# A change to a kernel

A Trainium2 kernel in Tile for eight cores. Each change is traced through the code before it is run; then its result is given, and at the end why.

## The inputs

From the reference program:

~~~python
kernel_name = 'mk_macaron_d1_jaxref_r8_ad4abf'
_drawn_inputs = setup_float32
def setup_float32(seed: int=0):
    np.random.seed(seed)
    _w = jnp.asarray
    def _L0_attn_setup():
        import jax, jax.numpy as jnp
        import numpy as np
        B, N, D = (4, 512, 128)
        EPS = 1e-05
        key = jax.random.key(0)
        kx, kq, kk, kv, ka, kg, ko = jax.random.split(key, 7)
        s = D ** (-0.5)
        return {'x': jax.random.normal(kx, (B, N, D), dtype=jnp.float32), 'gamma': jnp.ones((D,), dtype=jnp.float32), 'wq': jax.random.normal(kq, (D, D), dtype=jnp.float32) * s, 'wk': jax.random.normal(kk, (D, D), dtype=jnp.float32) * s, 'wv': jax.random.normal(kv, (D, D), dtype=jnp.float32) * s, 'wa': jax.random.normal(ka, (D, 2 * D), dtype=jnp.float32) * s, 'wg': jax.random.normal(kg, (D, D), dtype=jnp.float32) * s, 'wo': jax.random.normal(ko, (D, D), dtype=jnp.float32) * s}
    _L0_attn_in = _L0_attn_setup()
    def _L0_ffn_setup():
        import jax, jax.numpy as jnp
        import numpy as np
        B, S, D, E, H = (2, 128, 128, 16, 256)
        TOP_K = 2
        TEMP = 1.0
        key = jax.random.key(0)
        ks = jax.random.split(key, 4)
        sc_d = 1.0 / np.sqrt(D)
        sc_h = 1.0 / np.sqrt(H)
        return {'x': jax.random.normal(ks[0], (B, S, D), dtype=jnp.float32), 'Wr': jax.random.normal(ks[1], (D, E), dtype=jnp.float32) * sc_d, 'br': jnp.zeros((E,), dtype=jnp.float32), 'W1': jax.random.normal(ks[2], (E, D, H), dtype=jnp.float32) * sc_d, 'b1': jnp.zeros((E, H), dtype=jnp.float32), 'W2': jax.random.normal(ks[3], (E, H, D), dtype=jnp.float32) * sc_h, 'b2': jnp.zeros((E, D), dtype=jnp.float32)}
    _L0_ffn_in = _L0_ffn_setup()
    _d = {'L0_attn_x': _L0_attn_in['x'], 'L0_attn_gamma': _L0_attn_in['gamma'], 'L0_attn_wq': _L0_attn_in['wq'], 'L0_attn_wk': _L0_attn_in['wk'], 'L0_attn_wv': _L0_attn_in['wv'], 'L0_attn_wa': _L0_attn_in['wa'], 'L0_attn_wg': _L0_attn_in['wg'], 'L0_attn_wo': _L0_attn_in['wo'], 'L0_ffn_Wr': _L0_ffn_in['Wr'], 'L0_ffn_br': _L0_ffn_in['br'], 'L0_ffn_W1': _L0_ffn_in['W1'], 'L0_ffn_b1': _L0_ffn_in['b1'], 'L0_ffn_W2': _L0_ffn_in['W2'], 'L0_ffn_b2': _L0_ffn_in['b2']}
    _x0 = _d['L0_attn_x']
    _d['L0_attn_x'] = jax.random.normal(jax.random.fold_in(jax.random.key(0), 1), (32, 256, 128), dtype=_x0.dtype)
    del _x0
    return _d
def setup_float32(seed=0):
    import zlib
    import numpy as np
    out = dict(_drawn_inputs(seed))
    spreads = {'L0_attn_gamma': (1.0, 0.2),
     'L0_ffn_br': (0.0, 0.1),
     'L0_ffn_b1': (0.0, 0.1),
     'L0_ffn_b2': (0.0, 0.1)}
    factors = {}
    for name, (base, spread) in spreads.items():
        noise = np.random.default_rng([zlib.crc32(name.encode()), seed]).standard_normal(out[name].shape)
        drawn = base * np.exp(spread * noise) if base else spread * noise
        out[name] = jnp.asarray(drawn.astype(out[name].dtype))
    for name, factor in factors.items():
        out[name] = (out[name] * factor).astype(out[name].dtype)
    return out
def setup_inputs():
    return {k: jnp.asarray(v).astype(jnp.bfloat16) for k, v in setup_float32(0).items()}
~~~

## The kernel

This version passes the check below.

~~~python
import math
import concourse.bass as bass
import concourse.tile as tile
from concourse import mybir
from concourse.kernels.custom_comms.mesh import tile_mesh_allgather_device
F32 = mybir.dt.float32
BF = mybir.dt.bfloat16
I32 = mybir.dt.int32
U32 = mybir.dt.uint32
ACT = mybir.ActivationFunctionType
OP = mybir.AluOpType
ET = mybir.EngineType
D = 128
E = 16
NU = 4
T = 256
NT = T // 128
NP = E // 2
ALPHA = 0.25
def input_shard_spec():
    return {"L0_attn_x": (("core_a", "core_b", "hbm"), None, None)}
def kernel(tc, ins, outs):
    nc = tc.nc
    x_in = ins["L0_attn_x"]
    out = outs[0]
    V, S, G, PE = nc.vector, nc.scalar, nc.gpsimd, nc.tensor
    from contextlib import ExitStack
    with ExitStack() as ctx:
        const = ctx.enter_context(tc.sbuf_pool(name="const", bufs=1))
        work = ctx.enter_context(tc.sbuf_pool(name="work", bufs=1))
        hpool = ctx.enter_context(tc.sbuf_pool(name="hpool", bufs=9))
        dram = ctx.enter_context(tc.tile_pool(name="dram", bufs=1, space=bass.MemoryType.DRAM))
        ph = ctx.enter_context(tc.psum_pool(name="ph", bufs=2))
        py = ctx.enter_context(tc.psum_pool(name="py", bufs=1))
        pm = ctx.enter_context(tc.psum_pool(name="pm", bufs=1))
        xtok = const.tile([128, NU, NT, D], BF, name="xtok")
        xflat = x_in[:, :, :].flatten().rearrange("(u p t d) -> p u t d", u=NU, p=128, t=NT)
        W1r = const.tile([128, E, 256], BF, name="W1r")
        W1 = const.tile([128, E, 256], BF, name="W1")
        W2 = const.tile([128, E * 2, D], BF, name="W2")
        w1v = ins["L0_ffn_W1"][:, :, :].rearrange("e d h -> d e h")
        w2v = ins["L0_ffn_W2"][:, :, :].rearrange("e (c h) o -> h (e c) o", c=2)
        wr_t = const.tile([128, E], BF, name="wr_t")
        br_t = const.tile([128, E], BF, name="br_t")
        b1_t = const.tile([1, E * 256], BF, name="b1_t")
        b2_t = const.tile([E, D], BF, name="b2_t")
        wa_raw = const.tile([128, 6, D], BF, name="wa_raw")
        wo_raw = const.tile([128, D], BF, name="wo_raw")
        gam = const.tile([128, 1], BF, name="gam")
        nc.sync.dma_start(out=xtok[:, 0], in_=xflat[:, 0])
        nc.scalar.dma_start(out=wr_t[:], in_=ins["L0_ffn_Wr"][:, :])
        nc.sync.dma_start(out=W1r[:, 0:4], in_=w1v[:, 0:4])
        nc.scalar.dma_start(out=b1_t[:], in_=ins["L0_ffn_b1"][:, :].rearrange("e h -> (e h)").unsqueeze(0))
        nc.scalar.dma_start(out=br_t[:], in_=ins["L0_ffn_br"][:].unsqueeze(0).to_broadcast([128, E]))
        nc.sync.dma_start(out=W1r[:, 4:10], in_=w1v[:, 4:10])
        nc.sync.dma_start(out=xtok[:, 1:4], in_=xflat[:, 1:4])
        nc.sync.dma_start(out=W1r[:, 10:16], in_=w1v[:, 10:16])
        nc.scalar.dma_start(out=b2_t[:], in_=ins["L0_ffn_b2"][:, :])
        nc.sync.dma_start(out=W2[:, 0:8], in_=w2v[:, 0:8])
        nc.sync.dma_start(out=W2[:, 8:20], in_=w2v[:, 8:20])
        nc.sync.dma_start(out=W2[:, 20:32], in_=w2v[:, 20:32])
        for i, nm in enumerate(("wq", "wk", "wv", "wg")):
            nc.sync.dma_start(out=wa_raw[:, i], in_=ins["L0_attn_" + nm][:, :])
        nc.sync.dma_start(out=wa_raw[:, 4:6], in_=ins["L0_attn_wa"][:, :].rearrange("d (c o) -> d c o", c=2))
        nc.sync.dma_start(out=wo_raw[:], in_=ins["L0_attn_wo"][:, :])
        nc.sync.dma_start(out=gam[:], in_=ins["L0_attn_gamma"][:].unsqueeze(1))
        S.preload_act_table_set("gelu_and_others")
        ident = const.tile([128, 128], BF, name="ident")
        onesb = const.tile([128, 128], BF, name="onesb")
        V.memset(onesb[:], 1.0)
        G.affine_select(out=ident[:], in_=onesb[:], compare_op=OP.is_equal, fill=0.0, base=0,
                        pattern=[[-1, 128]], channel_multiplier=1)
        idx_t = const.tile([128, E], F32, name="idx_t")
        G.iota(idx_t[:], pattern=[[1, E]], base=0, channel_multiplier=0, allow_small_or_imprecise_dtypes=True)
        o128 = const.tile([128, 1], BF, name="o128")
        V.memset(o128[:], 1.0 / 128)
        mhalf = const.tile([128, NT], F32, name="mhalf")
        V.memset(mhalf[:], -0.5)
        halfpi = const.tile([128, 1], F32, name="halfpi")
        V.memset(halfpi[:], math.pi / 2)
        inva = const.tile([1, 128], BF, name="inva")
        V.memset(inva[:], 1.0 / (128 * ALPHA))
        Cm = const.tile([128, 128], BF, name="Cm")
        V.tensor_scalar(out=Cm[:], in0=ident[:], scalar1=-1.0 / 128, scalar2=None, op0=OP.add)
        brp = const.tile([128, E], F32, name="brp")
        G.tensor_scalar(out=brp[:], in0=idx_t[:], scalar1=-2e-6, scalar2=None, op0=OP.mult)
        G.tensor_tensor(out=brp[:], in0=brp[:], in1=br_t[:], op=OP.add)
        wc32 = const.tile([128, E], F32, name="wc32")
        wchi = const.tile([128, E], BF, name="wchi")
        wclo = const.tile([128, E], BF, name="wclo")
        wa = const.tile([128, 6, D], BF, name="wa")
        wo = const.tile([128, D], BF, name="wo")
        gam32 = const.tile([128, 1], F32, name="gam32")
        scr = dram.tile([2, NU, E, T], BF, name="scr")
        free = ["pm0", "pm1", "pm2"]
        uid = [0]
        def acq():
            while not free:
                yield
            return free.pop(0)
        def ps(slot, shape, dt=F32):
            uid[0] += 1
            return pm.tile(shape, dt, name=f"{slot}_{uid[0]}", tag=slot)
        def wt(nm, u, dt=F32, shape=None):
            uid[0] += 1
            return work.tile(shape or [128, T], dt, name=f"{nm}_{u}_{uid[0]}", tag=f"{nm}{u}")
        def prep_attn():
            G.tensor_copy(out=gam32[:], in_=gam[:])
            G.tensor_scalar(out=wa[:], in0=wa_raw[:], scalar1=gam32[:], scalar2=None, op0=OP.mult)
            G.tensor_scalar(out=wo[:], in0=wo_raw[:], scalar1=0.5, scalar2=None, op0=OP.mult)
        def prep_router():
            s = free.pop(0)
            pwc = ps(s, [128, E])
            PE.matmul(pwc[:], lhsT=Cm[:], rhs=wr_t[:], start=True, stop=True)
            V.tensor_copy(out=wc32[:], in_=pwc[:])
            free.append(s)
            V.tensor_copy(out=wchi[:], in_=wc32[:])
            V.tensor_tensor(out=wclo[:], in0=wc32[:], in1=wchi[:], op=OP.subtract)
        def fold_w1(g):
            s = yield from acq()
            pw = ps(s, [128, 2, 256])
            pwf = pw[:].rearrange("p e h -> p (e h)")
            PE.matmul(pwf, lhsT=Cm[:], rhs=W1r[:, 2 * g:2 * g + 2].rearrange("p e h -> p (e h)"), start=True, stop=False)
            PE.matmul(pwf, lhsT=inva[:], rhs=b1_t[:, 512 * g:512 * g + 512], start=False, stop=True)
            yield
            S.copy(out=W1[:, 2 * g:2 * g + 2], in_=pw[:])
            free.append(s)
        def center(xb, u):
            s = yield from acq()
            pc = ps(s, [128, T])
            PE.matmul(pc[:], lhsT=Cm[:], rhs=xb, start=True, stop=True)
            yield
            xcb = wt("xcb", u, BF)
            S.copy(out=xcb[:], in_=pc[:])
            free.append(s)
            yield
            sq = wt("sq", u, BF)
            V.tensor_tensor(out=sq[:], in0=xcb[:], in1=xcb[:], op=OP.mult)
            yield
            return xcb, sq
        def spread(scale, xcb, u):
            dg = wt("dg", u, BF, [128, NT, 128])
            for t in range(NT):
                V.tensor_scalar(out=dg[:, t], in0=ident[:], scalar1=scale[:, t:t + 1], scalar2=None, op0=OP.mult)
            yield
            s = yield from acq()
            pb = ps(s, [128, T])
            PE.matmul(pb[:], lhsT=onesb[:], rhs=dg[:].rearrange("p t k -> p (t k)"), start=True, stop=True)
            yield
            xn = wt("xn", u, BF)
            V.tensor_tensor(out=xn[:], in0=xcb[:], in1=pb[:], op=OP.mult)
            free.append(s)
            return xn
        ready = {}
        def moe_pre(u, layer, xT, xhi):
            xcb, sq = yield from center(xhi, u)
            s = yield from acq()
            pst = ps(s, [128, NT, 32])
            for t in range(NT):
                cs = slice(128 * t, 128 * t + 128)
                if layer == 1:
                    PE.matmul(pst[:, t, :E], lhsT=xhi[:, cs], rhs=wchi[:], start=True, stop=False)
                    PE.matmul(pst[:, t, :E], lhsT=xhi[:, cs], rhs=wclo[:], start=False, stop=True)
                else:
                    PE.matmul(pst[:, t, :E], lhsT=xT[:, cs], rhs=wc32[:], start=True, stop=True)
                PE.matmul(pst[:, t, E:E + 1], lhsT=sq[:, cs], rhs=o128[:], start=True, stop=True)
            yield
            pss = wt("pss", u, F32, [128, NT, E + 1])
            V.tensor_copy(out=pss[:], in_=pst[:, :, :E + 1])
            free.append(s)
            ve = wt("ve", u, F32, [128, NT])
            V.tensor_scalar(out=ve[:], in0=pss[:, :, E], scalar1=1e-5, scalar2=None, op0=OP.add)
            yield
            rs = wt("rs", u, F32, [128, NT])
            G.tensor_tensor(out=rs[:], in0=ve[:], in1=mhalf[:], op=OP.pow)
            yield
            xn0 = yield from spread(rs, xcb, u)
            xn = wt("xs", u, BF)
            V.tensor_scalar(out=xn[:], in0=xn0[:], scalar1=ALPHA, scalar2=None, op0=OP.add)
            ready[(layer, u)] = xn
            yield
            bc = lambda a: a.unsqueeze(2).to_broadcast([128, NT, E])
            lg = wt("lg", u, F32, [128, NT, E])
            V.tensor_tensor(out=lg[:], in0=pss[:, :, :E], in1=bc(rs[:]), op=OP.mult)
            V.tensor_tensor(out=lg[:], in0=lg[:], in1=brp[:].unsqueeze(1).to_broadcast([128, NT, E]), op=OP.add)
            t8 = wt("t8", u, F32, [128, NT, 8])
            for t in range(NT):
                V.max(out=t8[:, t], in_=lg[:, t])
            yield
            dl = wt("dl", u, F32, [128, NT])
            V.tensor_tensor(out=dl[:], in0=t8[:, :, 0], in1=t8[:, :, 1], op=OP.subtract)
            c1 = wt("c1", u, F32, [128, NT, E])
            c2 = wt("c2", u, F32, [128, NT, E])
            V.tensor_tensor(out=c1[:], in0=lg[:], in1=bc(t8[:, :, 0]), op=OP.is_ge)
            V.tensor_tensor(out=c2[:], in0=lg[:], in1=bc(t8[:, :, 1]), op=OP.is_ge)
            yield
            th = wt("th", u, F32, [128, NT])
            S.activation(out=th[:], in_=dl[:], func=ACT.Tanh, scale=0.5)
            yield
            w2h = wt("w2h", u, F32, [128, NT])
            V.tensor_scalar(out=w2h[:], in0=th[:], scalar1=-0.5, scalar2=0.5, op0=OP.mult, op1=OP.add)
            V.tensor_tensor(out=c1[:], in0=c1[:], in1=bc(th[:]), op=OP.mult)
            V.tensor_tensor(out=c1[:], in0=c1[:], in1=bc(w2h[:]), op=OP.add)
            cb = wt("cb", u, BF, [128, NT, E])
            V.tensor_tensor(out=cb[:], in0=c1[:], in1=c2[:], op=OP.mult)
            yield
            s = yield from acq()
            pct = ps(s, [E, T], BF)
            for t in range(NT):
                PE.transpose(pct[:, 128 * t:128 * t + 128], cb[:, t], ident[:])
            yield
            cT = wt("cT", u, BF, [E, T])
            V.tensor_copy(out=cT[:], in_=pct[:])
            free.append(s)
            nc.sync.dma_start(out=scr[layer // 2, u], in_=cT[:])
            B = wt("B", u, BF, [128, E, T])
            for q in range(2):
                es = slice(8 * q, 8 * q + 8)
                nc.sync.dma_start(out=B[:, es], in_=scr[layer // 2, u, es].unsqueeze(0).to_broadcast([128, 8, T]))
            ready[(layer, u, "B")] = (cT, B)
        xTs = {}
        def pre1(u):
            s = yield from acq()
            pt = ps(s, [128, NT, 128], BF)
            for t in range(NT):
                PE.transpose(pt[:, t], xtok[:, u, t], ident[:])
            yield
            xT = wt("xT", u, BF)
            V.tensor_copy(out=xT[:].rearrange("d (p t) -> d t p", t=NT), in_=pt[:])
            free.append(s)
            xTs[u] = xT
            yield
            yield from moe_pre(u, 1, xT[:], xT[:])
        def chain(u, x1):
            xhi = wt("xh2", u, BF)
            V.tensor_copy(out=xhi[:], in_=x1[:])
            yield
            xcb, sq = yield from center(xhi[:], u)
            s = yield from acq()
            pst = ps(s, [128, NT])
            for t in range(NT):
                PE.matmul(pst[:, t:t + 1], lhsT=sq[:, 128 * t:128 * t + 128], rhs=o128[:], start=True, stop=True)
            yield
            ve = wt("ve", u, F32, [128, NT])
            V.tensor_scalar(out=ve[:], in0=pst[:], scalar1=1.0 + 1e-5 / 128, scalar2=1e-10 / 128, op0=OP.mult, op1=OP.add)
            free.append(s)
            yield
            sc = wt("rs", u, F32, [128, NT])
            G.tensor_tensor(out=sc[:], in0=ve[:], in1=mhalf[:], op=OP.pow)
            yield
            xr = yield from spread(sc, xcb, u)
            yield
            s = yield from acq()
            paa = ps(s, [128, 2, T])
            for i in range(2):
                PE.matmul(paa[:, i], lhsT=wa[:, 4 + i], rhs=xr[:], start=True, stop=True)
            yield
            aa = wt("aa", u, F32, [128, 2, T])
            S.copy(out=aa[:], in_=paa[:])
            free.append(s)
            s = yield from acq()
            pkv = ps(s, [128, 2, T])
            for i in range(2):
                PE.matmul(pkv[:, i], lhsT=wa[:, 1 + i], rhs=xr[:], start=True, stop=True)
            yield
            ar, ai = aa[:, 0], aa[:, 1]
            s2 = wt("s2", u, F32, [128, 2, T])
            G.tensor_tensor(out=s2[:], in0=aa[:], in1=aa[:], op=OP.mult)
            ks = wt("ks", u, BF)
            S.copy(out=ks[:], in_=pkv[:, 0])
            yield
            kv = wt("kv", u, BF)
            V.tensor_tensor(out=kv[:], in0=ks[:], in1=pkv[:, 1], op=OP.mult)
            free.append(s)
            s = yield from acq()
            pqg = ps(s, [128, 2, T])
            PE.matmul(pqg[:, 0], lhsT=wa[:, 0], rhs=xr[:], start=True, stop=True)
            PE.matmul(pqg[:, 1], lhsT=wa[:, 3], rhs=xr[:], start=True, stop=True)
            yield
            r2 = wt("r2", u)
            V.scalar_tensor_tensor(out=r2[:], in0=s2[:, 0], scalar=1e-30, in1=s2[:, 1], op0=OP.add, op1=OP.add)
            tg = wt("tg", u)
            S.activation(out=tg[:], in_=pqg[:, 1], func=ACT.Tanh, scale=0.5)
            yi = wt("yi", u)
            V.tensor_scalar(out=yi[:].bitcast(U32), in0=r2[:].bitcast(U32), scalar1=-0.5, scalar2=1597463007.0,
                            op0=OP.mult, op1=OP.add)
            yield
            qg = wt("qg", u, BF)
            V.scalar_tensor_tensor(out=qg[:], in0=tg[:], scalar=1.0, in1=pqg[:, 1], op0=OP.add, op1=OP.mult)
            V.tensor_tensor(out=qg[:], in0=qg[:], in1=pqg[:, 0], op=OP.mult)
            free.append(s)
            na = wt("na", u)
            for it in range(2):
                G.tensor_tensor(out=na[:], in0=yi[:], in1=yi[:], op=OP.mult)
                G.tensor_tensor(out=na[:], in0=na[:], in1=r2[:], op=OP.mult)
                yield
                V.scalar_tensor_tensor(out=na[:], in0=na[:], scalar=-3.0, in1=yi[:], op0=OP.add, op1=OP.mult)
                V.tensor_scalar(out=yi[:], in0=na[:], scalar1=-0.5, scalar2=None, op0=OP.mult)
                yield
            r = wt("r", u)
            G.tensor_tensor(out=r[:], in0=yi[:], in1=r2[:], op=OP.mult)
            yield
            yield
            den = wt("tg", u)
            V.scalar_tensor_tensor(out=den[:].bitcast(U32), in0=ar.bitcast(U32), scalar=0x80000000,
                                   in1=r[:].bitcast(U32), op0=OP.bitwise_and, op1=OP.bitwise_or)
            V.tensor_tensor(out=den[:], in0=den[:], in1=ar, op=OP.add)
            tm = wt("tm", u)
            S.activation(out=tm[:], in_=r[:], func=ACT.Tanh, scale=0.5)
            yield
            rec = wt("rec", u)
            V.reciprocal(out=rec[:], in_=den[:])
            V.tensor_tensor(out=rec[:], in0=rec[:], in1=ai, op=OP.mult)
            m = wt("m", u)
            V.tensor_scalar(out=m[:], in0=den[:], scalar1=0.0, scalar2=math.pi / 2, op0=OP.is_lt, op1=OP.mult)
            mag = tm
            G.tensor_scalar(out=mag[:], in0=tm[:], scalar1=0.5, scalar2=0.5, op0=OP.mult, op1=OP.add)
            yield
            at = wt("r", u)
            S.activation(out=at[:], in_=rec[:], func=ACT.Arctan)
            ph_ = wt("yi", u)
            V.tensor_tensor_scan(out=ph_[:], data0=at[:], data1=m[:], initial=0.0, op0=OP.add, op1=OP.add)
            f = wt("na", u)
            ki = wt("rec", u, I32)
            V.tensor_scalar(out=ki[:], in0=ph_[:], scalar1=1.0 / math.pi, scalar2=None, op0=OP.mult)
            V.scalar_tensor_tensor(out=f[:], in0=ki[:], scalar=-math.pi, in1=ph_[:], op0=OP.mult, op1=OP.add)
            af = wt("r2", u)
            V.tensor_scalar(out=af[:].bitcast(U32), in0=f[:].bitcast(U32), scalar1=0x7FFFFFFF, scalar2=None, op0=OP.bitwise_and)
            sn, cn = wt("sn", u, BF), wt("cn", u, BF)
            S.activation(out=sn[:], in_=f[:], func=ACT.Sin, scale=1.9999)
            S.activation(out=cn[:], in_=af[:], func=ACT.Sin, scale=-1.9999, bias=halfpi[:])
            yield
            wre, wim = wt("wre", u, BF), wt("wim", u, BF)
            V.tensor_tensor(out=wim[:], in0=kv[:], in1=sn[:], op=OP.mult)
            V.tensor_tensor(out=wre[:], in0=kv[:], in1=cn[:], op=OP.mult)
            zr, zi = wt("zr", u, BF), wt("zi", u, BF)
            V.tensor_tensor_scan(out=zi[:], data0=mag[:], data1=wim[:], initial=0.0, op0=OP.mult, op1=OP.add)
            V.tensor_tensor_scan(out=zr[:], data0=mag[:], data1=wre[:], initial=0.0, op0=OP.mult, op1=OP.add)
            yield
            V.tensor_tensor(out=zi[:], in0=zi[:], in1=sn[:], op=OP.mult)
            V.tensor_tensor(out=zr[:], in0=zr[:], in1=cn[:], op=OP.mult)
            V.tensor_tensor(out=zr[:], in0=zr[:], in1=zi[:], op=OP.add)
            V.tensor_tensor(out=zr[:], in0=zr[:], in1=qg[:], op=OP.mult)
            yield
            s = yield from acq()
            po = ps(s, [128, T])
            PE.matmul(po[:], lhsT=wo[:], rhs=zr[:], start=True, stop=True)
            yield
            x2 = wt("x2", u)
            V.tensor_tensor(out=x2[:], in0=x1[:], in1=po[:], op=OP.add)
            free.append(s)
            xh3 = wt("xh3", u, BF)
            V.tensor_copy(out=xh3[:], in_=x2[:])
            x2s[u] = x2
            yield
            yield from moe_pre(u, 3, x2[:], xh3[:])
        x2s = {}
        def post3(u, y):
            x3 = wt("x3", u, BF)
            V.scalar_tensor_tensor(out=x3[:], in0=y[:], scalar=0.5, in1=x2s[u][:], op0=OP.mult, op1=OP.add)
            s = yield from acq()
            pt = ps(s, [128, NT, 128], BF)
            xv = x3[:].rearrange("d (p t) -> d t p", t=NT)
            for t in range(NT):
                PE.transpose(pt[:, t], xv[:, t], ident[:])
            if u < NU - 1:
                yield
            mine = wt("mine", u, BF, [128, NT * D])
            S.copy(out=mine[:], in_=pt[:].rearrange("p t d -> p (t d)"))
            free.append(s)
            every = const.tile([128, 8, NT * D], BF, name=f"every{u}", tag=f"every{u % 2}")
            tile_mesh_allgather_device(tc, every[:], mine[:], "R p f -> S p R f", replica_groups=[list(range(8))])
            ov = out[:, :, :].flatten().rearrange("(r u p f) -> u p r f", r=8, u=NU, p=128)
            nc.sync.dma_start(out=ov[u], in_=every[:])
        side = []
        def tick():
            for g in list(side):
                try:
                    next(g)
                except StopIteration:
                    side.remove(g)
        pairs = [(l, u, q) for l in (1, 3) for u in range(NU) for q in range(NP)]
        ht, hst, yt = {}, {}, {}
        def do_w1(k):
            l, u, q = pairs[k]
            while (l, u) not in ready:
                tick()
            xn = ready[(l, u)]
            hp = ph.tile([128, 2, 2, T], F32, name=f"hp{k}", tag="hp")
            for j in range(2):
                for c in range(2):
                    PE.matmul(hp[:, j, c], lhsT=W1[:, 2 * q + j, 128 * c:128 * c + 128], rhs=xn[:], start=True, stop=True)
            h = hpool.tile([128, 2, 2, T], BF, name=f"h{k}", tag="h")
            S.activation(out=h[:], in_=hp[:], func=ACT.Gelu)
            ht[k] = h
        def do_hs(k):
            l, u, q = pairs[k]
            while (l, u, "B") not in ready:
                tick()
            cT, B = ready[(l, u, "B")]
            hs = hpool.tile([128, 2, 2, T], BF, name=f"hs{k}", tag="hs", bufs=4)
            eng = V
            eng.tensor_tensor(out=hs[:], in0=ht.pop(k)[:], in1=B[:, 2 * q:2 * q + 2].unsqueeze(2).to_broadcast([128, 2, 2, T]), op=OP.mult)
            hst[k] = hs
        def do_w2(k):
            l, u, q = pairs[k]
            cT, B = ready[(l, u, "B")]
            xn = ready[(l, u)]
            hs = hst.pop(k)
            if q == 0:
                yt[(l, u)] = py.tile([128, T], F32, name=f"y{l}{u}", tag="py")
                PE.matmul(yt[(l, u)][:], lhsT=Cm[:], rhs=xn[:], start=True, stop=False)
                PE.matmul(yt[(l, u)][:], lhsT=b2_t[:], rhs=cT[:], start=False, stop=False)
            y = yt[(l, u)]
            for j in range(2):
                for c in range(2):
                    PE.matmul(y[:], lhsT=W2[:, 4 * q + 2 * j + c], rhs=hs[:, j, c], start=False,
                              stop=(q == NP - 1 and j == 1 and c == 1))
            if q == NP - 1:
                if l == 1:
                    x1 = wt("x1", u)
                    V.scalar_tensor_tensor(out=x1[:], in0=y[:], scalar=0.5, in1=xTs[u][:], op0=OP.mult, op1=OP.add)
                    side.append(chain(u, x1))
                else:
                    side.append(post3(u, y))
        def folds():
            for g in range(NP):
                yield from fold_w1(g)
        side.append(pre1(0))
        tick()
        prep_router()
        tick()
        tick()
        tick()
        tick()
        side.append(folds())
        for i in range(4):
            tick()
        side.append(pre1(1))
        while (1, 0) not in ready:
            tick()
        prep_attn()
        nh = nw = 0
        N = len(pairs)
        for k in range(N + 12):
            if k < N:
                do_w1(k)
                tick()
            if k == 2:
                side.append(pre1(2))
            if k == 6:
                side.append(pre1(3))
            lag = max(1, 6 - max(0, k - 6)) if k < N else 0
            n = 0
            while nh < N and nh <= min(k - lag, N - 1) and n < 2:
                do_hs(nh)
                nh += 1
                n += 1
            while nw < min(nh - (1 if nh < N else 0), N):
                do_w2(nw)
                nw += 1
            tick()
        while side:
            tick()
~~~

## The check

Each version is built for the chip and then run in the instruction-level simulator with its race detector on. The run must end, and the outputs must be finite and agree with the reference within bounds. A version can fail by a data race, a semaphore race, a deadlock, NaN or inf, wrong values, a read of memory that it has not written, or a refusal by the build. The simulator fills memory that was never written with NaN and refuses most reads of bytes that still belong to an earlier tile. Tile gives a tile its slot at its first write; tiles of one tag take their slots in the order in which the code first writes them, while other ready work may be reordered; a deadlock over slots is found when the kernel is built.

## Change 1, to the kernel above

~~~diff
--- before.py
+++ after.py
@@ -135,13 +135,13 @@
             free.append(s)
             yield
             sq = wt("sq", u, BF)
-            V.tensor_tensor(out=sq[:], in0=xcb[:], in1=xcb[:], op=OP.mult)
+            G.tensor_tensor(out=sq[:], in0=xcb[:], in1=xcb[:], op=OP.mult)
             yield
             return xcb, sq
         def spread(scale, xcb, u):
             dg = wt("dg", u, BF, [128, NT, 128])
             for t in range(NT):
-                V.tensor_scalar(out=dg[:, t], in0=ident[:], scalar1=scale[:, t:t + 1], scalar2=None, op0=OP.mult)
+                G.tensor_scalar(out=dg[:, t], in0=ident[:], scalar1=scale[:, t:t + 1], scalar2=None, op0=OP.mult)
             yield
             s = yield from acq()
             pb = ps(s, [128, T])
@@ -181,28 +181,28 @@
             yield
             bc = lambda a: a.unsqueeze(2).to_broadcast([128, NT, E])
             lg = wt("lg", u, F32, [128, NT, E])
-            V.tensor_tensor(out=lg[:], in0=pss[:, :, :E], in1=bc(rs[:]), op=OP.mult)
-            V.tensor_tensor(out=lg[:], in0=lg[:], in1=brp[:].unsqueeze(1).to_broadcast([128, NT, E]), op=OP.add)
+            G.tensor_tensor(out=lg[:], in0=pss[:, :, :E], in1=bc(rs[:]), op=OP.mult)
+            G.tensor_tensor(out=lg[:], in0=lg[:], in1=brp[:].unsqueeze(1).to_broadcast([128, NT, E]), op=OP.add)
             t8 = wt("t8", u, F32, [128, NT, 8])
             for t in range(NT):
                 V.max(out=t8[:, t], in_=lg[:, t])
             yield
             dl = wt("dl", u, F32, [128, NT])
-            V.tensor_tensor(out=dl[:], in0=t8[:, :, 0], in1=t8[:, :, 1], op=OP.subtract)
+            G.tensor_tensor(out=dl[:], in0=t8[:, :, 0], in1=t8[:, :, 1], op=OP.subtract)
             c1 = wt("c1", u, F32, [128, NT, E])
             c2 = wt("c2", u, F32, [128, NT, E])
-            V.tensor_tensor(out=c1[:], in0=lg[:], in1=bc(t8[:, :, 0]), op=OP.is_ge)
-            V.tensor_tensor(out=c2[:], in0=lg[:], in1=bc(t8[:, :, 1]), op=OP.is_ge)
+            G.tensor_tensor(out=c1[:], in0=lg[:], in1=bc(t8[:, :, 0]), op=OP.is_ge)
+            G.tensor_tensor(out=c2[:], in0=lg[:], in1=bc(t8[:, :, 1]), op=OP.is_ge)
             yield
             th = wt("th", u, F32, [128, NT])
             S.activation(out=th[:], in_=dl[:], func=ACT.Tanh, scale=0.5)
             yield
             w2h = wt("w2h", u, F32, [128, NT])
-            V.tensor_scalar(out=w2h[:], in0=th[:], scalar1=-0.5, scalar2=0.5, op0=OP.mult, op1=OP.add)
-            V.tensor_tensor(out=c1[:], in0=c1[:], in1=bc(th[:]), op=OP.mult)
-            V.tensor_tensor(out=c1[:], in0=c1[:], in1=bc(w2h[:]), op=OP.add)
+            G.tensor_scalar(out=w2h[:], in0=th[:], scalar1=-0.5, scalar2=0.5, op0=OP.mult, op1=OP.add)
+            G.tensor_tensor(out=c1[:], in0=c1[:], in1=bc(th[:]), op=OP.mult)
+            G.tensor_tensor(out=c1[:], in0=c1[:], in1=bc(w2h[:]), op=OP.add)
             cb = wt("cb", u, BF, [128, NT, E])
-            V.tensor_tensor(out=cb[:], in0=c1[:], in1=c2[:], op=OP.mult)
+            G.tensor_tensor(out=cb[:], in0=c1[:], in1=c2[:], op=OP.mult)
             yield
             s = yield from acq()
             pct = ps(s, [E, T], BF)
@@ -233,7 +233,7 @@
             yield from moe_pre(u, 1, xT[:], xT[:])
         def chain(u, x1):
             xhi = wt("xh2", u, BF)
-            V.tensor_copy(out=xhi[:], in_=x1[:])
+            G.tensor_copy(out=xhi[:], in_=x1[:])
             yield
             xcb, sq = yield from center(xhi[:], u)
             s = yield from acq()
@@ -294,8 +294,8 @@
                 G.tensor_tensor(out=na[:], in0=yi[:], in1=yi[:], op=OP.mult)
                 G.tensor_tensor(out=na[:], in0=na[:], in1=r2[:], op=OP.mult)
                 yield
-                V.scalar_tensor_tensor(out=na[:], in0=na[:], scalar=-3.0, in1=yi[:], op0=OP.add, op1=OP.mult)
-                V.tensor_scalar(out=yi[:], in0=na[:], scalar1=-0.5, scalar2=None, op0=OP.mult)
+                G.tensor_scalar(out=na[:], in0=na[:], scalar1=-0.5, scalar2=1.5, op0=OP.mult, op1=OP.add)
+                G.tensor_tensor(out=yi[:], in0=yi[:], in1=na[:], op=OP.mult)
                 yield
             r = wt("r", u)
             G.tensor_tensor(out=r[:], in0=yi[:], in1=r2[:], op=OP.mult)
@@ -337,7 +337,7 @@
             V.tensor_tensor_scan(out=zi[:], data0=mag[:], data1=wim[:], initial=0.0, op0=OP.mult, op1=OP.add)
             V.tensor_tensor_scan(out=zr[:], data0=mag[:], data1=wre[:], initial=0.0, op0=OP.mult, op1=OP.add)
             yield
-            V.tensor_tensor(out=zi[:], in0=zi[:], in1=sn[:], op=OP.mult)
+            G.tensor_tensor(out=zi[:], in0=zi[:], in1=sn[:], op=OP.mult)
             V.tensor_tensor(out=zr[:], in0=zr[:], in1=cn[:], op=OP.mult)
             V.tensor_tensor(out=zr[:], in0=zr[:], in1=zi[:], op=OP.add)
             V.tensor_tensor(out=zr[:], in0=zr[:], in1=qg[:], op=OP.mult)
@@ -350,7 +350,7 @@
             V.tensor_tensor(out=x2[:], in0=x1[:], in1=po[:], op=OP.add)
             free.append(s)
             xh3 = wt("xh3", u, BF)
-            V.tensor_copy(out=xh3[:], in_=x2[:])
+            G.tensor_copy(out=xh3[:], in_=x2[:])
             x2s[u] = x2
             yield
             yield from moe_pre(u, 3, x2[:], xh3[:])
~~~

### Trace

1. The diff, hunk by hunk:
   - `center`: the square `sq` (bf16, [128,256]) moves from V to G. Tags `xcb{u}` and `sq{u}`.
   - `spread`: two `tensor_scalar` writes into `dg` [128,2,128] move to G, with a pointer scalar `scale[:, t:t+1]`.
   - `moe_pre`: `lg` (two ops), `dl`, `c1`, `c2`, `w2h`, two more `c1` ops and `cb` move to G.
   - `chain` start: the copy `xhi` moves to G.
   - Newton loop: two V ops become a G `tensor_scalar` and a G `tensor_tensor`, with new algebra.
   - After the scans: `zi *= sn` moves to G.
   - Before layer 3: the copy `xh3` moves to G.
   - No tile, tag, shape, PSUM slot, yield or DMA is added or removed.

2. Does any moved op now give GpSimd a PSUM operand? The Trainium skill's PSUM page says GpSimd can neither read nor write PSUM, and such an operand is refused. Operands in turn:
   - `sq` reads `xcb`, a `wt` tile; S has already copied `pc` out into it.
   - `dg` reads `ident` (const) and `rs`/`sc` (work).
   - `lg` reads `pss`, filled by `V.tensor_copy(out=pss[:], in_=pst[:, :, :E + 1])`, so it reads the SBUF copy and not `pst`.
   - `t8`, `th`, `c1`, `c2`, `w2h` and `cb` are all `wt` tiles, and `brp` is const.
   - `xhi` reads `x1`, made by `x1 = wt("x1", u)`. `xh3` reads `x2`, also `wt`. `zi` and `sn` are `wt`; `na` and `yi` likewise.
   - The true PSUM readers stay on V or S, among them `xn` with `pb`, `ve` with `pst` in `chain`, `kv` with `pkv`, `qg` with `pqg`, `x2` with `po`.

   No PSUM operand reaches G.

3. Newton algebra. Before: na = yi²·r2; na = (na − 3)·yi; yi = −0.5·na, so yi(1.5 − 0.5·yi²·r2). After: `scalar1=-0.5, scalar2=1.5, op0=OP.mult, op1=OP.add` gives na = 1.5 − 0.5·yi²·r2, and `in0=yi[:], in1=na[:]` gives the same product. Try r2 = 4 with yi = 0.48: yi²·r2 = 0.9216. The old form gives (−2.0784·0.48)·(−0.5) = 0.498816; the new gives 1.0392·0.48 = 0.498816. At the floor r2 = 1e-30, yi is near 1e15 and yi² near 1e30, which is finite in fp32. At most last-bit rounding differs.

4. Would such rounding get amplified? `r = yi*r2` feeds `den`, which is `ar` plus r carrying ar's sign, so nothing cancels there. The ratio `ai/den` stays within about ±1 for Arctan. The phase scan over 256 steps accumulates errors around 1e-7 each, small beside bf16 `sn` and `cn`. A last-bit change can occasionally flip a bf16 rounding and thereby a near-tied layer-3 expert; that exposure already exists against any reference, and the change does not widen it materially.

5. Loop aliasing in Newton. Trip 0 on G: na = yi², na *= r2, na = 1.5 − 0.5na, yi *= na. Trip 1 repeats on the new yi. Then `r` reads yi. In-place elementwise use has equal element positions in input and output. The initial `yi` comes from V through a U32 bitcast, and the first G read of it is a tracked cross-engine dependency on the same tile. What of G following G? The GPSIMD page warns that cores are not synchronised between consecutive instructions when partitions cross cores. Each op here maps partition p to partition p, so every core rereads only its own 16 partitions, and the tile accesses are tracked as well.

6. Routing equality. `c1` needs lg ≥ the maximum, where `V.max` read the same stored fp32 `lg`. The comparison is against stored values, so exactly one (or tied) top element is found whichever engine compares. `lg` itself is fp32 multiply then fp32 add of `brp`, stored between, as before. c1 = is_top·th + w2h: for the top, th + 0.5 − 0.5th = 0.5 + 0.5th; for the second, 0.5 − 0.5th. Then c2 masks. The order on G is w2h, c1·th, c1 + w2h, cb, and `th` comes from S beforehand.

7. Legality of the G forms. Two-op immediates on G already occur in `mag`. A pointer scalar on G with bf16 data occurs in `prep_attn`: `scalar1=gam32[:]`, fp32 [128,1]; `scale[:, t:t+1]` is also fp32 [128,1]. A narrowing output appears there too (`wa` bf16). Broadcast APs of shape [128,2,16] with step 0 have dim 0 as partitions. `is_ge` and `subtract` as `tensor_tensor` ops on GpSimd are new to this kernel; the Trainium skill does not say whether GpSimd takes a compare there. Nothing printed forbids it, but this is the least supported point.

8. Slots. Could a moved first write deadlock on a bufs=1 tag? `sq0` is written in layer 1, in `chain`, then in layer 3. Each old `sq` is last read by the `pst` matmuls before the next `center` writes. `dg0` is last read by the `pb` matmul before the next `spread`. `xh20` is read by `center` only, once per u. `na0` becomes `f` after `r` is computed, and `yi0` becomes `ph_` after the read by `r`. Code order is unchanged, so every old reader still precedes the new tile's first write.

9. Cross-engine ordering at the scans: `V.tensor_tensor_scan(out=zi...)`, then G `zi*sn`, then V `zr + zi`. The first and last are V with G between, all on one tile, so Tile derives both waits. `zr*cn` on V touches another tile and may overlap. `dg[:, 0]` and `dg[:, 1]` both precede the `pb` matmul that reads the whole `dg`. Nothing is left unordered.

10. G also takes more work beside the all-gather, whose body is not printed, so how it uses G is unknown. All eight cores run the same stream, and no moved op depends on a gather result: `every` is read only by the output DMA. Port contention with V blocks for an instruction's length, not for ever.

11. Weighing: no fault was found. The riskiest new access is `lg` on G, closed by the `pss` copy out of PSUM. The residual risk is a refusal of `is_ge` on GpSimd, then small value drift. The forecast is a pass.

Verdict before the run: it passes the check (chance of passing: 89 in 100).

### Result

The version was refused by the build.

~~~text
AssertionError: tensor_tensor on nc.gpsimd: is_ge with in0 dt.float32, in1 dt.float32 and out dt.float32 has no Pool-engine datapath: with a floating-point out the Pool engine runs only pow, or add, subtract and mult on floating-point inputs (neuron-cc: NCC_IBIR766 "the Pool engine only supports pow/add/subtract/mult for float TensorTensor", or NCC_IXCG966 / NCC_IXCG083 when in0 is a 32- or 64-bit integer); use nc.vector.tensor_tensor
~~~

## Why change 1 failed

Another version passed the same check. Against the failing version:

~~~diff
--- before.py
+++ after.py
@@ -191,8 +191,8 @@
             G.tensor_tensor(out=dl[:], in0=t8[:, :, 0], in1=t8[:, :, 1], op=OP.subtract)
             c1 = wt("c1", u, F32, [128, NT, E])
             c2 = wt("c2", u, F32, [128, NT, E])
-            G.tensor_tensor(out=c1[:], in0=lg[:], in1=bc(t8[:, :, 0]), op=OP.is_ge)
-            G.tensor_tensor(out=c2[:], in0=lg[:], in1=bc(t8[:, :, 1]), op=OP.is_ge)
+            V.tensor_tensor(out=c1[:], in0=lg[:], in1=bc(t8[:, :, 0]), op=OP.is_ge)
+            V.tensor_tensor(out=c2[:], in0=lg[:], in1=bc(t8[:, :, 1]), op=OP.is_ge)
             yield
             th = wt("th", u, F32, [128, NT])
             S.activation(out=th[:], in_=dl[:], func=ACT.Tanh, scale=0.5)
~~~

The build stops in `moe_pre`, on the two compares the change moves to the Pool engine: `G.tensor_tensor(out=c1[:], in0=lg[:], in1=bc(t8[:, :, 0]), op=OP.is_ge)` and the matching line for `c2`. `lg`, `t8`, `c1` and `c2` are all allocated as `F32`, so each is an `is_ge` with two fp32 inputs and an fp32 output.

The deciding rule comes from the message: with a floating-point output, a Pool `tensor_tensor` runs only `pow`, or `add`, `subtract` and `mult` on floating-point inputs. `is_ge` is not among them. The assertion does not name the tile. The `c1` line is written first and is likely the one that raised it; the `c2` line has the same dtypes and operator and would be refused on its own.

The other moved `tensor_tensor` lines use `mult`, `add` or `subtract` on float tiles, which the rule admits, and the existing `OP.pow` against `mhalf` is admitted too.

The repair puts both compares back on `V` and changes nothing else. That cures the fault, because the unsupported instructions no longer exist and every other move to `G` stays. The passing run shows that those remaining moves build and agree with the reference.

On a chip. The build refuses this version, so no program exists and nothing reaches a chip.

The trace in hindsight. Step 7 went wrong. It noticed that "`is_ge` and `subtract` as `tensor_tensor` ops on GpSimd are new to this kernel", then let them through with "Nothing printed forbids it": the absence of a rule was taken as permission, although the step also called this its least supported point. The precedents listed there were `tensor_scalar` forms, which say nothing of `tensor_tensor`. Its "narrowing output" precedent is also wrong as stated: `wa_raw` and `wa` are both `BF`, so that line narrows no fp32 tile, whereas the moved `cb`, `xhi` and `xh3` lines do.

The printed code gave a warning: every Pool `tensor_tensor` in the passing kernel is `add`, `mult` or `pow`, and both `is_ge` compares sat on `V`. That leaves the operator without a precedent on Pool in this kernel but does not prove a refusal; the rule itself stands only in the message. `subtract`, doubted in the same breath, is allowed. Step 11 named this residual risk but weighed it too lightly.

Step 6 argued that the compare gives the same value on whichever engine runs it, which presupposed that Pool can run it.

Step 4's claim that the phase scan's errors are "around 1e-7 each" was asserted, not computed. Step 8 says `xh20` is "read by `center` only, once per u"; that holds, since layer 3 uses `xh3`.

To carry over. When elementwise work moves from `nc.vector` to `nc.gpsimd`, check each `tensor_tensor` by operator and dtype: with floating-point inputs and a floating-point output Pool runs only `pow`, `add`, `subtract` and `mult`, so a compare such as `is_ge` is refused.
